# A change to a kernel

A Trainium2 kernel in raw Bass. Each change is traced through the code before it is run; then its result is given, and at the end why.

## The inputs

From the reference program:

~~~python
kernel_name = 'mk_flamingo_gated_d1_seqx_r4_92b591'
~~~

The reference program's inputs, by name, type and shape:

~~~text
x: float32 [8, 100, 1024]
ctx_4096: float32 [8, 361, 1024]
g_xattn: float32 [1]
g_ffn: float32 [1]
L0_ffn_W_gate: float32 [1024, 8]
L0_ffn_b_gate: float32 [8]
L0_ffn_W_e: float32 [8, 1024, 1024]
L0_ffn_b_e: float32 [8, 1024]
~~~

## The kernel

This version passes the check below. Parts that the changes do not touch are left out, as marked.

~~~python
from contextlib import ExitStack
import concourse.bass as bass
from concourse import mybir
F32 = mybir.dt.float32
F32R = mybir.dt.float32r
F16 = mybir.dt.float16
I32 = mybir.dt.int32
ALU = mybir.AluOpType
ACT = mybir.ActivationFunctionType
AX = mybir.AxisListType
P = 128
EPS = 1e-5
TOP_K = 2
# ... lines 14 to 18 left out
def gated_block(nc, x, ctx_rows, ctx_cols, g_xattn, g_ffn, w_gate, b_gate, w_e, b_e, out):
    B, Q, D = x.shape
    KV = ctx_rows.shape[1]
    E = w_gate.shape[2]
# ... lines 23 to 28 stand in the diff
    LAST = len(KV_T) - 1
    HALF_TOK = HALF_B * Q
# ... lines 31 to 34 left out
    assert out.shape[0] == N_TOK + 2 * P and H == D and E == KD == B and N_TOK < FAR
    ORDER = [(0, 0), (1, 0), (0, 1), (1, 1)] + [(e, h) for e in range(2, E) for h in range(HALVES)]
    PLACE = {t: n for n, t in enumerate(ORDER)}
# ... lines 38 to 40 left out
    with es:
        def sem(name):
            return es.enter_context(nc.semaphore(name))
        def sb(name, shape, dt=F32):
            return es.enter_context(nc.sbuf_tensor(name, shape, dt))
        hn_rows = nc.dram_tensor("hn_rows", [N_TOK, D], F32, kind="Internal").ap()
        def region(plan):
            stack = ExitStack()
            made = [stack.enter_context(nc.sbuf_tensor(name, shape, dt)) for name, shape, dt in plan]
            return stack, made
        ident = sb("ident", [P, P])
        before = sb("before", [Q, Q], F16)
        ones = sb("ones", [Q, Q], F16)
# ... lines 54 to 60 stand in the diff
        spare_row = [sb(f"spare_row{h}", [P, 1]) for h in range(HALVES)]
        spare_shift = [sb(f"spare_shift{h}", [P, 1]) for h in range(HALVES)]
        seed_bits = sb("seed_bits", [Q, 2], I32)
        lower_e = sb("lower_e", [Q, E, E])
        zero = sb("zero", [P, 256])
        wg = sb("wg", [P, KD, E])
        bg = sb("bg", [P, E])
# ... lines 68 to 74 left out
        dst_token = sb("dst_token", [P, COLS], I32)
        idx_over = sb("idx_over", [P, 2], I32)
# ... lines 77 to 83 stand in the diff
        guess = [sb(f"guess{j}", [Q, 2]) for j in range(NEWTON)]
        guess_sq = sb("guess_sq", [Q, 2])
        inv_std = sb("inv_std", [Q, 2])
        shift = sb("shift", [Q, 2])
        neg_max = sb("neg_max", [Q, 1])
# ... lines 89 to 98 stand in the diff
        skip = sb("skip", [Q, E])
        slot_skip = sb("slot_skip", [Q, E])
        slot_of = sb("slot_of", [Q, E])
        picked = sb("picked", [Q, TOP_K, E])
        slot_i = sb("slot_i", [Q, TOP_K], I32)
        slot_col_i = sb("slot_col_i", [Q, TOP_K], I32)
        slot_row_i = sb("slot_row_i", [Q, TOP_K], I32)
        slot_col = sb("slot_col", [Q, TOP_K])
        slot_row = sb("slot_row", [Q, TOP_K])
        at_row = sb("at_row", [Q, TOP_K, P], F16)
        tok_col = sb("tok_col", [Q, TOP_K, COLS], F16)
# ... lines 110 to 118 left out
        wl = [sb("wl0", [P, KD, H], F32R), None]
        xg = [sb(f"xg{t}", [P, D]) for t in range(2)]
# ... lines 121 to 133 stand in the diff
        stack.close()
        stack, (raw1,) = region([("raw1", [P, KD, H], F32)])
# ... lines 136 to 139 left out
        bias = [sb(f"bias{t}", [P, H]) for t in range(2)]
        over_rows = sb("over_rows", [P, D])
        xh_over = sb("xh_over", [P, KD, P], F32R)
        xl_over = sb("xl_over", [P, KD, P], F32R)
        raw = [raw0, raw1]
        kT = [kT0, kT1]
# ... lines 146 to 159 stand in the diff
        def y_ps(n):
# ... lines 161 to 166 stand in the diff
        s_x0 = [sem(f"x0_loaded{h}") for h in range(2)]
        s_x = [sem(f"x_loaded{b}") for b in range(1, B)]
        s_kT = [[sem(f"kT_loaded{p}{h}") for h in range(2)] for p in range(2)]
        s_ctx = [[sem(f"ctx_loaded{p}{h}") for h in range(2)] for p in range(2)]
        s_raw = [[sem(f"raw_loaded{p}_{k}") for k in range(KD)] for p in range(2)]
# ... lines 172 to 174 left out
        s_qn = sem("qn_ready")
        s_hn = sem("hn_ready")
# ... lines 177 to 182 stand in the diff
        s_pT = sem("probs_turned")
# ... lines 184 to 193 stand in the diff
        s_sum = sem("chosen_summed")
        s_count = sem("counts_ready")
# ... lines 196 to 243 left out
        def _(sp):
            def load_x(b):
                sp.dma_start(x_all[:, b, :], x[b, :, :]).then_inc(s_x[b - 1], 16)
            def load_keys(b):
                for h in range(2):
                    ks = slice(h * KD // 2, (h + 1) * KD // 2)
                    sp.dma_start(kT[b % 2][:, ks, :], ctx_cols[b, :, ks, :]).then_inc(s_kT[b % 2][h], 16)
            def load_weights(e, k):
                sp.dma_start(raw[e % 2][:, k, :], w_e[e, k * P:(k + 1) * P, :]).then_inc(s_raw[e % 2][k], 16)
            def load_bias(e):
# ... lines 254 to 259 stand in the diff
            load_x(2)
            load_x(3)
            sp.wait_ge(s_scores, 1)
            load_keys(2)
            load_x(4)
            for b in range(2, B):
                if b + 1 < B:
                    sp.wait_ge(s_scores, b)
# ... lines 268 to 272 left out
            sp.wait_ge(s_pT, B)
            for k in range(KD):
                load_weights(1, k)
            sp.wait_ge(s_hn, B)
            sp.wait_ge(s_hstore, 16 * B)
            load_bias(0)
            load_bias(1)
            for e in range(2, E):
                for k in range(KD):
                    sp.wait_ge(s_wfree, KD * (e - 2) + k + 1)
                    load_weights(e, k)
                sp.wait_ge(s_yev, PLACE[e - 2, 1] + 1)
                load_bias(e)
        @block.tensor
# ... lines 287 to 301 stand in the diff
                    mm = nc.tensor.matmul(score_ps, qT[:, k, :], kT[b % 2][:, k, :], start=(k == 0), stop=(k == KD - 1))
# ... lines 303 to 346 stand in the diff
                    mm = nc.tensor.matmul(rank_ps, ones[:, :], chosen_sum[b // HALF_B][:, :], start=False, stop=True)
                mm.then_inc(s_rank, 1)
            def counts(half):
                pe.wait_ge(s_sum, HALF_B * (half + 1))
                nc.tensor.matmul(count_ps, ones[:, :], chosen_sum[half][:, :], start=True, stop=True
                                 ).then_inc(s_count, 1)
            def slots(b):
                pe.wait_ge(s_tok_col, b + 1)
                if b == HALF_B:
                    pe.wait_ge(s_tokens, 1)
                for c in range(TOP_K):
                    mm = nc.tensor.matmul(slot_ps, at_row[:, c, :], tok_col[:, c, :], start=(b % HALF_B == 0 and c == 0),
                                          stop=(b % HALF_B == HALF_B - 1 and c == TOP_K - 1))
                mm.then_inc(s_slots, 1)
            def turn_rows(into, rows):
                for k in range(KD):
                    mm = nc.tensor.transpose(into[:, k * P:(k + 1) * P], rows[:, k * P:(k + 1) * P], ident[:, :])
# ... lines 364 to 369 stand in the diff
                    pe.wait_ge(s_xl, n)
                turn_rows(xT_ps(n), xg[n % 2]).then_inc(s_xT, 1)
            HH, HL, LH = 0, 1, 2
            def multiply(high, low, p, k, into, products, first, last):
                for c in products:
                    rows, weights = ((high, wh[p]), (high, wl[p]), (low, wh[p]))[c]
                    for n in range(2):
                        mm = nc.tensor.matmul(into[:, n * HB:(n + 1) * HB], rows[:, k, :],
                                              weights[:, k, n * HB:(n + 1) * HB],
                                              start=(k == 0 and c == first), stop=(k == KD - 1 and c == last))
                return mm
            def tile(n, k, products=(HH, HL, LH), last=LH):
                return multiply(xh[n % 2], xl[n % 2], ORDER[n][0] % 2, k, y_ps(n), products, HH, last)
            def turn_over(over_before, j):
                pe.wait_ge(o_gath, 16 * (over_before + j) + 16)
                turn_rows(ps[1], over_rows).then_inc(o_xT, 1)
            def multiply_over(e, over_before, j):
# ... lines 387 to 389 left out
                for k in range(KD):
                    mm = multiply(xh_over, xl_over, e % 2, k, over_ps, (HH, HL, LH), HH, LH)
                mm.then_inc(o_mm, 1)
# ... lines 393 to 396 left out
            def overflow(e, over, over_before):
                with pe.If(over > 0):
                    multiply_over(e, over_before, 0)
                    with pe.If(over > 1):
                        with pe.Fori(1, OVER) as j:
                            with pe.If(over > j):
                                turn_over(over_before, j)
                                multiply_over(e, over_before, j)
# ... lines 405 to 457 stand in the diff
                if k == 3:
                    turn_tile(2)
# ... lines 460 to 463 left out
            mm.then_inc(s_mm, 1)
            for n in range(2, N_TILES):
# ... lines 466 to 475 left out
                for k in range(KD):
                    if half == 0:
                        pe.wait_ge(s_wl, KD * e + k + 1)
                    mm = tile(n, k)
                    if half == 1:
                        mm.then_inc(s_wfree, 1)
# ... lines 482 to 486 left out
                if half == 0:
                    mm.then_inc(s_mm, 1)
        @block.scalar
        def _(act):
            def normalise(dst, b, column_no, done):
                nc.scalar.activation(dst[:, :], x_all[:, b, :], ACT.Identity, bias=shift[:, column_no:column_no + 1],
                                     scale=inv_std[:, column_no:column_no + 1]).then_inc(done, 1)
            def normalise_query(b):
                act.wait_ge(s_xn, b + 1)
                if b > 0:
                    act.wait_ge(s_qT, 2 * b)
                normalise(qn, b, 1, s_qn)
# ... lines 499 to 525 stand in the diff
                nc.scalar.activation(wh[e % 2][:, k, :], raw[e % 2][:, k, :], ACT.Copy).then_inc(s_wh, 1)
            def split_rows(high, turned):
                return nc.scalar.activation(high[:, :, :].rearrange("p k m -> p (k m)"), turned[:, :], ACT.Copy)
            def split_tile(n):
                act.wait_ge(s_xT, n + 1)
                if n >= 2:
                    wait_multiplied(act, n - 2)
                split_rows(xh[n % 2], xT_ps(n)).then_inc(s_xh, 1)
# ... lines 534 to 539 left out
            def split_over(over_before, j):
                act.wait_ge(o_xT, over_before + j + 1)
                split_rows(xh_over, ps[1]).then_inc(o_xh, 1)
            def load_values(b):
                first, rows = KV_T[LAST]
# ... lines 545 to 572 stand in the diff
                    load_values(s + 1)
            normalise_hidden(B - 2)
# ... lines 575 to 588 stand in the diff
            over, over_before = overs(act, 0)
            with act.If(over > 0):
                split_over(over_before, 0)
            for n in range(2, N_TILES):
# ... lines 593 to 601 left out
                for k in early:
                    split_weights(w, k)
                if n + 1 < N_TILES:
                    split_tile(n + 1)
# ... lines 606 to 609 left out
                for k in late:
                    split_weights(w, k)
        @block.vector
        def _(dve):
            steps = [0]
            def link(ins):
                steps[0] += 1
                ins.then_inc(s_dve, 1)
                dve.wait_ge(s_dve, steps[0])
            def measure(b, column_no, h):
                nc_rows = x_all[:, b, h * 512:(h + 1) * 512]
                return nc.vector.bn_stats(stats[:, column_no, h, :], nc_rows)
            def measure_query(b):
                if b > 0:
                    dve.wait_ge(s_x[b - 1], 16)
                for h in range(2):
                    if b == 0:
                        dve.wait_ge(s_x0[h], 16)
                    last = measure(b, 1, h)
                return last
            def norm(call, last, first_col, end_col):
# ... lines 631 to 639 stand in the diff
                link(nc.vector.tensor_tensor(guess[0][:, cols].bitcast(I32), half_bits[:, cols], seed_bits[:, cols],
                                             ALU.add))
                for j in range(NEWTON):
                    r0 = guess[j][:, cols]
                    r1 = guess[j + 1][:, cols] if j + 1 < NEWTON else inv_std[:, cols]
                    link(nc.vector.tensor_tensor(guess_sq[:, cols], r0, r0, ALU.mult))
                    link(nc.vector.tensor_tensor(guess_sq[:, cols], guess_sq[:, cols], neg_half[:, cols], ALU.mult))
                    if j == NEWTON - 1 and call > 0:
                        dve.wait_ge(s_qn, min(call, B))
                        if call > 3:
# ... lines 650 to 662 stand in the diff
                    dve.wait_ge(s_tanh, 1)
                link(nc.vector.reciprocal(inv_sum[:, :], prob_sum[:, :]))
                nc.vector.tensor_tensor(coef[:, :], inv_sum[:, :], tgx[0:Q, :], ALU.mult).then_inc(s_coef, 1)
# ... lines 666 to 671 stand in the diff
                dve.wait_ge(s_h, b + 1)
            def measure_hidden(b):
# ... lines 674 to 692 stand in the diff
                if half == 1:
                    nc.vector.scalar_tensor_tensor(out=slot_skip[:, :], in0=rank_ps, scalar=float(P), in1=skip[:, :],
                                                   op0=ALU.is_ge, op1=ALU.mult)
                nc.vector.tensor_tensor(slot_of[:, :], rank_ps, expert_base[half][:, :], ALU.add
                                        ).then_inc(s_rank_read, 1)
                dve.wait_ge(s_rank_read, b + 1)
                if half == 1:
                    link(nc.vector.tensor_tensor(slot_of[:, :], slot_of[:, :], slot_skip[:, :], ALU.add))
                link(nc.vector.tensor_tensor(picked[:, :, :], slot_of[:, :].unsqueeze(1).to_broadcast([Q, TOP_K, E]),
                                             onehot[:, :, :], ALU.mult))
                with nc.allow_low_precision(reason="whole numbers below 2**13"):
                    link(nc.vector.tensor_reduce(slot_i[:, :], picked[:, :, :], AX.X, ALU.add))
                nc.vector.tensor_scalar(slot_col_i[:, :], slot_i[:, :], 7, None, ALU.logical_shift_right)
                link(nc.vector.tensor_scalar(slot_row_i[:, :], slot_i[:, :], P - 1, None, ALU.bitwise_and))
                nc.vector.tensor_copy(slot_col[:, :], slot_col_i[:, :])
                link(nc.vector.tensor_copy(slot_row[:, :], slot_row_i[:, :]))
                if b > 0:
                    dve.wait_ge(s_slots, b)
                for c in range(TOP_K):
                    nc.vector.tensor_scalar(at_row[:, c, :], iota_slot[:, :], slot_row[:, c:c + 1], None, ALU.is_equal)
                    last = nc.vector.tensor_scalar(tok_col[:, c, :], iota_col[:, :], slot_col[:, c:c + 1],
                                                   tok_far[:, b:b + 1], ALU.is_equal, ALU.mult)
                last.then_inc(s_tok_col, 1)
                if b % HALF_B == 0:
                    nc.vector.tensor_copy(chosen_sum[half][:, :], chosen[:, :]).then_inc(s_sum, 1)
                else:
                    dve.wait_ge(s_sum, b)
                    nc.vector.tensor_tensor(chosen_sum[half][:, :], chosen_sum[half][:, :], chosen[:, :], ALU.add
                                            ).then_inc(s_sum, 1)
            def name_tokens(half):
                dve.wait_ge(s_slots, HALF_B * (half + 1))
# ... lines 724 to 736 left out
                nc.vector.scalar_tensor_tensor(out=some(dst_token), in0=some(acc), scalar=spare_row[half][:, 0:1],
                                               in1=some(is_used), op0=ALU.add, op1=ALU.add).then_inc(s_tokens, 1)
# ... lines 739 to 741 left out
            def fill_table():
# ... lines 743 to 751 left out
                link(nc.vector.tensor_reduce(over_b[:, :], over_m[:, :, :], AX.X, ALU.add))
                nc.vector.tensor_copy(tile_table[:, 1, :], over_b[:, :]).then_inc(s_table, 1)
            def split_weights(e, k):
                dve.wait_ge(s_wh, KD * e + k + 1)
                nc.vector.tensor_tensor(wl[e % 2][:, k, :], raw[e % 2][:, k, :], wh[e % 2][:, k, :], ALU.subtract
                                        ).then_inc(s_wl, 1)
            def split_rows(low, high, turned):
                return nc.vector.tensor_tensor(low[:, :, :].rearrange("p k m -> p (k m)"), turned[:, :],
                                               high[:, :, :].rearrange("p k m -> p (k m)"), ALU.subtract)
            def split_tile(n):
                dve.wait_ge(s_xh, n + 1)
                split_rows(xl[n % 2], xh[n % 2], xT_ps(n)).then_inc(s_xl, 1)
            def finish(banks, e, dst, evacuated, n, ready):
                nc.vector.tensor_tensor(dst[:, :], banks[:, :], bias[e % 2][:, :], ALU.add).then_inc(evacuated, 1)
                dve.wait_ge(evacuated, n)
                nc.vector.tensor_scalar(dst[:, :], dst[:, :], 0.0, tgf_half[:, 0:1], ALU.max, ALU.mult
# ... lines 768 to 778 left out
            def split_over(over_before, j):
                dve.wait_ge(o_xh, over_before + j + 1)
                split_rows(xl_over, xh_over, ps[1]).then_inc(o_xl, 1)
            def evacuate_over(e, over_before, j):
                n = over_before + j
                dve.wait_ge(o_mm, n + 1)
# ... lines 785 to 803 stand in the diff
                    last = measure_query(s + 2)
                if s >= 1:
# ... lines 806 to 829 stand in the diff
            dve.wait_ge(s_hn, B)
            dve.wait_ge(s_tgf, 1)
# ... lines 832 to 837 left out
            for n in range(2, N_TILES):
# ... lines 839 to 852 left out
                for k in early:
                    split_weights(w, k)
                if n + 1 < N_TILES:
                    split_tile(n + 1)
# ... lines 857 to 860 left out
                for k in late:
                    split_weights(w, k)
            evacuate(N_TILES - 1)
        @block.gpsimd
        def _(pool):
            made = [0]
            g = nc.gpsimd
            def link(ins):
                made[0] += 1
                ins.then_inc(s_const0, 1)
            def count_up(t, pattern, base, channel):
                link(g.iota(t, pattern, base=base, channel_multiplier=channel, allow_small_or_imprecise_dtypes=True))
            link(g.memset(ident[:, :], 0.0))
            link(g.memset(before[:, :], 1.0))
            link(g.memset(lower_e[:, :, :], 1.0))
            link(g.iota(seed_bits[:, :], [[0, 2]], base=SEED_BITS, channel_multiplier=0))
            pool.wait_ge(s_const0, made[0])
            link(g.affine_select(out=ident[:, :], in_=ident[:, :], compare_op=ALU.not_equal, fill=1.0, base=0,
                                 pattern=[[-1, P]], channel_multiplier=1))
            link(g.affine_select(out=before[:, :], in_=before[:, :], compare_op=ALU.is_gt, fill=0.0, base=0,
                                 pattern=[[1, Q]], channel_multiplier=-1))
            link(g.affine_select(out=lower_e[:, :, :], in_=lower_e[:, :, :], compare_op=ALU.is_gt, fill=0.0, base=0,
# ... lines 883 to 889 stand in the diff
                count_up(expert_base[h][:, :], [[TILES_E * P, E]], h * (TILES_E - 1) * P, 0)
                count_up(spare_row[h][:, :], [[0, 1]], N_TOK + h * P, 1)
                count_up(spare_shift[h][:, :], [[0, 1]], FAR - N_TOK - h * P, -1)
            count_up(own_row[:, :], [[0, 1]], 0, 1)
            count_up(own_shift[:, :], [[0, 1]], FAR, -1)
            count_up(tok_far[:, :], [[Q, B]], -FAR, 1)
            pool.wait_ge(s_const0, made[0])
# ... lines 897 to 903 stand in the diff
            def store_normed(b):
                pool.wait_ge(s_hn, b + 1)
                g.dma_start(hn_rows[b * Q:(b + 1) * Q, :], hn[:, :]).then_inc(s_hnstore, 16)
            def gather(dst, idx, done, rows=hn_rows):
                g.indirect_dma_start(dst[:, :], None, rows, bass.IndirectOffsetOnAxis(idx, 0)).then_inc(done, 16)
# ... lines 909 to 914 left out
            def add_rows(rows, idx, added):
                g.indirect_dma_start(out, bass.IndirectOffsetOnAxis(idx, 0), rows[:, :], None,
                                     compute_op=ALU.add).then_inc(added, 16)
# ... lines 918 to 956 left out
            for s in range(1, B + 2):
                if s >= 2:
                    store_normed(s - 2)
                if s == 3:
# ... lines 961 to 967 stand in the diff
                    gather_tile(1)
# ... lines 969 to 993 left out
_INS = ["x", "ctx_4096", "g_xattn", "g_ffn", "L0_ffn_W_gate", "L0_ffn_b_gate", "L0_ffn_W_e", "L0_ffn_b_e"]
def kernel(**inputs):
    import numpy as np
# ... lines 997 to 1000 left out
    def give(name, a):
        a = np.ascontiguousarray(a)
        arrays[f"in_{name}"] = a
        args.append(nc.dram_tensor(f"in_{name}", a.shape, mybir.dt.from_np(a.dtype), kind="ExternalInput").ap())
    for name in _INS:
        a = np.asarray(inputs[name])
        if name == "L0_ffn_W_gate":
            a = a.reshape(-1, P, a.shape[1]).transpose(1, 0, 2)
# ... lines 1009 to 1015 stand in the diff
    r = run_bass_kernel_spmd(nc, [arrays], core_ids=[0])
    return r.results[0]["out_rows"][:b * q].reshape(b, q, d)
~~~

## The check

Each version is built for the chip and then run in the instruction-level simulator with its race detector on. The run must end, and the outputs must be finite and agree with the reference within bounds. A version can fail by a data race, a semaphore race, a deadlock, NaN or inf, wrong values, a read of memory that it has not written, or a refusal by the build. The simulator fills memory that was never written with NaN and refuses most reads of bytes that still belong to an earlier tile.

## Change 1, to the kernel above

~~~diff
--- before.py
+++ after.py
@@ -23,6 +23,8 @@
     H = w_e.shape[2]
     KD = D // P
     HB = H // 2
+    QE = Q + E
+    KVE = KV + E
     N_TOK = B * Q
     HALF_B = B // HALVES
     KV_T = [(a, min(P, KV - a)) for a in range(0, KV, P)]
@@ -54,7 +56,9 @@
         iota_slot = sb("iota_slot", [Q, P], F16)
         iota_col = sb("iota_col", [Q, COLS], F16)
         expert_base = [sb(f"expert_base{h}", [Q, E]) for h in range(HALVES)]
-        choice_no = sb("choice_no", [Q, TOP_K, E])
+        expert_no = sb("expert_no", [Q, TOP_K, E])
+        ones_f = sb("ones_f", [P, Q])
+        gate_sum = sb("gate_sum", [Q, E])
         tok_far = sb("tok_far", [Q, B])
         own_row = sb("own_row", [P, 1])
         own_shift = sb("own_shift", [P, 1])
@@ -77,7 +81,8 @@
         slot_acc = sb("slot_acc", [P, COLS])
         is_used = sb("is_used", [P, COLS])
         stats = sb("stats", [Q, 2, 2, 6])
-        mean_var = sb("mean_var", [Q, 2, 2])
+        mean_var = [sb(f"mean_var{r}", [Q, 2, 2]) for r in range(4)]
+        std = [sb(f"std{r}", [Q, 1]) for r in range(2)]
         var_eps = sb("var_eps", [Q, 2])
         neg_half = sb("neg_half", [Q, 2])
         half_bits = sb("half_bits", [Q, 2], I32)
@@ -89,10 +94,13 @@
         prob_sum = sb("prob_sum", [Q, 1])
         inv_sum = sb("inv_sum", [Q, 1])
         coef = sb("coef", [Q, 1])
+        from_query = [sb(f"from_query{r}", [Q, E]) for r in range(2)]
+        from_both = sb("from_both", [Q, E])
+        centred = sb("centred", [Q, E])
+        mean_gap = sb("mean_gap", [Q, 1])
         logit = sb("logit", [Q, E])
-        above = sb("above", [Q, E, E])
-        tied = sb("tied", [Q, E, E])
-        place = sb("place", [Q, E])
+        top = sb("top", [Q, E])
+        top_no = sb("top_no", [Q, E], mybir.dt.uint32)
         onehot = sb("onehot", [Q, TOP_K, E])
         chosen = sb("chosen", [Q, E], F16)
         chosen_sum = [sb(f"chosen_sum{h}", [Q, E], F16) for h in range(HALVES)]
@@ -121,13 +129,12 @@
         xh = [sb(f"xh{t}", [P, KD, P], F32R) for t in range(2)]
         xl = [sb(f"xl{t}", [P, KD, P], F32R) for t in range(2)]
         hn = sb("hn", [Q, D])
-        hnT = sb("hnT", [P, KD, Q])
         stack, (kT0, kT1, qT, probs, _) = region([
-            ("kT0", [P, KD, KV], F32), ("kT1", [P, KD, KV], F32), ("qT", [P, KD, Q], F32),
-            ("probs", [Q, KV], F32), ("gap0", [P, (32768 - 2 * KD * KV * 4 - KD * Q * 4 - KV * 4 - 32) // 4], F32)])
+            ("kT0", [P, KD, KVE], F32), ("kT1", [P, KD, KVE], F32), ("qT", [P, KD, QE], F32),
+            ("probs", [QE, KV], F32), ("gap0", [P, (32768 - 2 * KD * KVE * 4 - KD * QE * 4 - KV * 4 - 32) // 4], F32)])
         stack2, (ctx0, ctx1, probsT, qn, _) = region([
-            ("ctx0", [P, len(KV_T), D], F32), ("ctx1", [P, len(KV_T), D], F32), ("probsT", [P, len(KV_T), Q], F32),
-            ("qn", [Q, D], F32), ("gap1", [P, (32768 - 2 * len(KV_T) * D * 4 - len(KV_T) * Q * 4 - D * 4 - 32) // 4], F32)])
+            ("ctx0", [P, len(KV_T), D], F32), ("ctx1", [P, len(KV_T), D], F32), ("probsT", [P, len(KV_T), QE], F32),
+            ("qn", [Q, D], F32), ("gap1", [P, (32768 - 2 * len(KV_T) * D * 4 - len(KV_T) * QE * 4 - D * 4 - 32) // 4], F32)])
         stack3, (x_all,) = region([("x_all", [Q, B, D], F32)])
         stack3.close()
         stack2.close()
@@ -146,14 +153,13 @@
         ctx_t = [ctx0, ctx1]
         ps = [es.enter_context(nc.psum_tensor(f"ps{j}", [P, 2 * 512], F32)) for j in range(4)]
         att_ps = ps[0][0:Q, 0:D]
-        hT_ps = [ps[1][:, 0:512], ps[1][:, 512:1024]]
-        logit_ps = ps[1][0:Q, 512 + 400:512 + 400 + E]
+        gate_ps = ps[1][0:Q, 512:512 + E]
         qT_ps = [ps[2][:, 0:512], ps[1][:, 0:512]]
-        score_ps = ps[2][0:Q, 512:512 + KV]
+        score_ps = ps[2][0:QE, 512:512 + KVE]
         slot_ps = ps[3][:, 0:COLS]
-        probsT_ps = ps[3][:, 512:512 + len(KV_T) * Q]
-        rank_ps = ps[3][0:Q, 512 + 304:512 + 304 + E]
-        count_ps = ps[3][0:Q, 512 + 320:512 + 320 + E]
+        probsT_ps = ps[3][:, 512:512 + len(KV_T) * QE]
+        rank_ps = ps[3][0:Q, 512 + 328:512 + 328 + E]
+        count_ps = ps[3][0:Q, 512 + 344:512 + 344 + E]
         over_ps = ps[0]
         def xT_ps(n):
             return ps[(2, 0)[n]] if n < 2 else ps[1]
@@ -161,6 +167,10 @@
             return ps[(2, 0)[n]] if n < 2 else ps[3 if n % 2 == 0 else 2]
         s_const0 = sem("const_filled")
         s_const = sem("const_ready")
+        s_gate = sem("gate_loaded")
+        s_gate_sum = sem("gate_summed")
+        s_gate_read = sem("gate_sum_read")
+        s_gate_q = sem("gate_among_queries")
         s_params = sem("params_loaded")
         s_tanh = sem("tanh_ready")
         s_tgf = sem("tgf_half_ready")
@@ -177,6 +187,7 @@
         s_qT = sem("q_turned")
         s_qTe = sem("qT_ready")
         s_scores = sem("scores_ready")
+        s_keys = sem("key_parts_ready")
         s_negmax = sem("neg_max_ready")
         s_probs = sem("probs_ready")
         s_coef = sem("coef_ready")
@@ -184,10 +195,7 @@
         s_pTe = sem("probsT_ready")
         s_att = sem("attention_ready")
         s_h = sem("h_ready")
-        s_hT = sem("hn_turned")
-        s_hTe = sem("hnT_ready")
-        s_logit_ps = sem("logits_multiplied")
-        s_logit = sem("logits_read")
+        s_from_query = sem("query_part_read")
         s_chosen = sem("chosen_ready")
         s_rank = sem("ranks_ready")
         s_rank_read = sem("ranks_read")
@@ -254,6 +262,7 @@
                 sp.dma_start(bias[e % 2][:, :], b_e[e, :].partition_broadcast(P)).then_inc(s_bias[e % 2], 16)
             for h in range(2):
                 sp.dma_start(x_all[:, 0, h * 512:(h + 1) * 512], x[0, :, h * 512:(h + 1) * 512]).then_inc(s_x0[h], 16)
+            sp.dma_start(wg[:, :, :], w_gate).then_inc(s_gate, 16)
             load_keys(0)
             load_x(1)
             load_keys(1)
@@ -287,15 +296,22 @@
         def _(pe):
             def turn_queries(b):
                 pe.wait_ge(s_qn, b + 1)
-                if b >= 3:
-                    pe.wait_ge(s_hTe, 2 * (b - 2))
                 for g in range(2):
                     for j in range(4):
                         mm = nc.tensor.transpose(qT_ps[g][:, j * Q:(j + 1) * Q],
                                                  qn[:, (4 * g + j) * P:(4 * g + j + 1) * P], ident[0:Q, 0:Q])
                     mm.then_inc(s_qT, 1)
+            def sum_gate():
+                pe.wait_ge(s_gate, 16)
+                for k in range(KD):
+                    mm = nc.tensor.matmul(gate_ps, ones_f[:, :], wg[:, k, :], start=(k == 0), stop=(k == KD - 1))
+                mm.then_inc(s_gate_sum, 1)
             def scores(b):
                 pe.wait_ge(s_qTe, 2 * b + 2)
+                if b == 0:
+                    pe.wait_ge(s_gate_q, 1)
+                else:
+                    pe.wait_ge(s_from_query, b)
                 for k in range(KD):
                     if k % (KD // 2) == 0:
                         pe.wait_ge(s_kT[b % 2][k // (KD // 2)], 16 * (b // 2 + 1))
@@ -303,44 +319,33 @@
                 mm.then_inc(s_scores, 1)
             def turn_probs(b):
                 pe.wait_ge(s_probs, b + 1)
-                if b >= 3:
-                    pe.wait_ge(s_rank_read, b - 2)
+                if b >= 2:
+                    pe.wait_ge(s_rank_read, b - 1)
                 for a, (first, rows) in enumerate(KV_T):
-                    mm = nc.tensor.transpose(probsT_ps[0:rows, a * Q:(a + 1) * Q], probs[:, first:first + rows],
-                                             ident[0:Q, 0:Q])
+                    mm = nc.tensor.transpose(probsT_ps[0:rows, a * QE:(a + 1) * QE], probs[:, first:first + rows],
+                                             ident[0:QE, 0:QE])
                 mm.then_inc(s_pT, 1)
             def attend(b):
                 pe.wait_ge(s_pTe, b + 1)
                 if b > 0:
                     pe.wait_ge(s_h, b)
+                else:
+                    pe.wait_ge(s_gate_read, 1)
+                for a, (_, rows) in enumerate(KV_T):
+                    nc.tensor.matmul(gate_ps, probsT[0:rows, a, 0:Q], probsT[0:rows, a, Q:QE], start=(a == 0),
+                                     stop=(a == LAST))
                 for n in range(2):
                     for a, (_, rows) in enumerate(KV_T):
                         if n == 0 and a in (0, LAST):
                             pe.wait_ge(s_ctx[b % 2][a // LAST], 16 * (b // 2 + 1))
-                        mm = nc.tensor.matmul(att_ps[:, n * 512:(n + 1) * 512], probsT[0:rows, a, :],
+                        mm = nc.tensor.matmul(att_ps[:, n * 512:(n + 1) * 512], probsT[0:rows, a, 0:Q],
                                               ctx_t[b % 2][0:rows, a, n * 512:(n + 1) * 512],
                                               start=(a == 0), stop=(a == LAST))
                 mm.then_inc(s_att, 1)
-            def turn_hidden(b):
-                pe.wait_ge(s_hn, b + 1)
-                if b > 0:
-                    pe.wait_ge(s_logit, b)
-                for g in range(2):
-                    for j in range(4):
-                        mm = nc.tensor.transpose(hT_ps[g][:, j * Q:(j + 1) * Q],
-                                                 hn[:, (4 * g + j) * P:(4 * g + j + 1) * P], ident[0:Q, 0:Q])
-                    mm.then_inc(s_hT, 1)
-            def logits(b):
-                pe.wait_ge(s_hTe, 2 * b + 2)
-                if b == 0:
-                    pe.wait_ge(s_params, 64)
-                for k in range(KD):
-                    mm = nc.tensor.matmul(logit_ps, hnT[:, k, :], wg[:, k, :], start=(k == 0), stop=(k == KD - 1))
-                mm.then_inc(s_logit_ps, 1)
             def ranks(b):
                 first = b % HALF_B == 0
                 pe.wait_ge(s_chosen, b + 1)
-                pe.wait_ge(s_pTe, min(b + 3, B))
+                pe.wait_ge(s_pTe, min(b + 2, B))
                 mm = nc.tensor.matmul(rank_ps, before[:, :], chosen[:, :], start=True, stop=first)
                 if not first:
                     pe.wait_ge(s_sum, b)
@@ -364,6 +369,8 @@
                 return mm
             def turn_tile(n):
                 pe.wait_ge(s_gath[n % 2], 16 * (n // 2 + 1))
+                if n == 0:
+                    pe.wait_ge(s_from_query, B)
                 if n == 1:
                     pe.wait_ge(s_h, B)
                 if n >= 3:
@@ -405,53 +412,40 @@
                         pe.nop()
                     pe.nop()
             pe.wait_ge(s_const, 1)
+            sum_gate()
             turn_queries(0)
             for s in range(B):
                 scores(s)
-                if s >= 3:
-                    ranks(s - 3)
-                    if s == HALF_B + 3:
+                if s >= 2:
+                    ranks(s - 2)
+                    if s == HALF_B + 2:
                         counts(0)
-                if s >= 2:
-                    turn_hidden(s - 2)
                 if s >= 1:
                     attend(s - 1)
                 if s + 1 < B:
                     turn_queries(s + 1)
+                turn_probs(s)
                 if s >= 2:
-                    logits(s - 2)
-                turn_probs(s)
-                if s >= 3:
-                    slots(s - 3)
+                    slots(s - 2)
             turn_tile(0)
-            ranks(B - 3)
-            turn_hidden(B - 2)
+            ranks(B - 2)
             attend(B - 1)
-            logits(B - 2)
-            slots(B - 3)
             pe.wait_ge(s_wl, KD)
             pe.wait_ge(s_xl, 1)
             for k in range(KD):
                 mm = tile(0, k)
                 if k == 1:
                     turn_tile(1)
-                if k == 3:
-                    ranks(B - 2)
-                    turn_hidden(B - 1)
+                    slots(B - 2)
                 if k == 4:
-                    logits(B - 1)
-                if k == 5:
-                    slots(B - 2)
-                if k == 6:
                     ranks(B - 1)
             mm.then_inc(s_mm, 1)
+            slots(B - 1)
+            counts(1)
             pe.wait_ge(s_xl, 2)
             for k in range(KD):
                 pe.wait_ge(s_wh, KD + k + 1)
                 tile(1, k, (HH, LH), None)
-                if k == 1:
-                    slots(B - 1)
-                    counts(1)
             for k in range(KD):
                 pe.wait_ge(s_wl, KD + k + 1)
                 mm = tile(1, k, (HL,), HL)
@@ -499,27 +493,32 @@
             def normalise_hidden(b):
                 act.wait_ge(s_xn, b + 4)
                 if b > 0:
-                    act.wait_ge(s_hT, 2 * b)
                     act.wait_ge(s_hnstore, 16 * b)
                 normalise(hn, b, 0, s_hn)
-            def evacuate_turned(b, turned, banks, dst, done):
+            def evacuate_query(b):
                 for g in range(2):
-                    act.wait_ge(turned, 2 * b + g + 1)
-                    nc.scalar.activation(dst[:, 4 * g:4 * g + 4, :].rearrange("p k q -> p (k q)"),
-                                         banks[g][:, 0:4 * Q], ACT.Copy).then_inc(done, 1)
+                    act.wait_ge(s_qT, 2 * b + g + 1)
+                    nc.scalar.activation(qT[:, 4 * g:4 * g + 4, 0:Q],
+                                         qT_ps[g][:, 0:4 * Q].rearrange("p (k q) -> p k q", q=Q), ACT.Copy
+                                         ).then_inc(s_qTe, 1)
             def evacuate_probs(b):
                 act.wait_ge(s_pT, b + 1)
                 rows = KV_T[LAST][1]
-                nc.scalar.activation(probsT[:, 0:LAST, :].rearrange("p a q -> p (a q)"), probsT_ps[:, 0:LAST * Q],
+                nc.scalar.activation(probsT[:, 0:LAST, :].rearrange("p a q -> p (a q)"), probsT_ps[:, 0:LAST * QE],
                                      ACT.Copy)
-                nc.scalar.activation(probsT[0:rows, LAST, :], probsT_ps[0:rows, LAST * Q:(LAST + 1) * Q], ACT.Copy
+                nc.scalar.activation(probsT[0:rows, LAST, :], probsT_ps[0:rows, LAST * QE:(LAST + 1) * QE], ACT.Copy
                                      ).then_inc(s_pTe, 1)
             def exponentials(b):
+                act.wait_ge(s_scores, b + 1)
+                if b > 0:
+                    act.wait_ge(s_pT, b)
+                first = Q // 32 * 32
+                nc.scalar.activation(probs[first:QE, :], score_ps[first:QE, 0:KV], ACT.Copy).then_inc(s_keys, 1)
+                act.wait_ge(s_keys, b + 1)
                 act.wait_ge(s_negmax, b + 1)
                 if b > 0:
                     act.wait_ge(s_coef, b)
-                    act.wait_ge(s_pT, b)
-                nc.scalar.activation(probs[:, :], score_ps, ACT.Exp, bias=neg_max[:, :], accum_out=prob_sum[:, :]
+                nc.scalar.activation(probs[0:Q, :], score_ps[0:Q, 0:KV], ACT.Exp, bias=neg_max[:, :], accum_out=prob_sum[:, :]
                                      ).then_inc(s_probs, 1)
             def split_weights(e, k):
                 act.wait_ge(s_raw[e % 2][k], 16 * (e // 2 + 1))
@@ -545,28 +544,28 @@
                 act.dma_start(ctx_t[b % 2][:, 0:LAST, :], ctx_rows[b, 0:first, :].rearrange("(a p) d -> p a d", p=P)
                              ).then_inc(s_ctx[b % 2][0], 16)
                 act.dma_start(ctx_t[b % 2][0:rows, LAST, :], ctx_rows[b, first:KV, :]).then_inc(s_ctx[b % 2][1], 16)
+            act.wait_ge(s_gate, 16)
+            nc.scalar.activation(qT[:, :, Q:QE], wg[:, :, :], ACT.Copy).then_inc(s_gate_q, 1)
             normalise_query(0)
             load_values(0)
-            evacuate_turned(0, s_qT, qT_ps, qT, s_qTe)
+            evacuate_query(0)
             normalise_query(1)
             load_values(1)
-            act.wait_ge(s_params, 64)
+            act.wait_ge(s_params, 48)
             nc.scalar.activation(tgx[:, :], gx[:, :], ACT.Tanh).then_inc(s_tanh, 1)
             nc.scalar.activation(tgf[:, :], gf[:, :], ACT.Tanh).then_inc(s_tanh, 1)
             act.wait_ge(s_tanh, 2)
             nc.scalar.mul(tgf_half[:, :], tgf[:, :], 1.0 / TOP_K).then_inc(s_tgf, 1)
             for s in range(B):
+                if 1 <= s and s + 1 < B:
+                    normalise_query(s + 1)
                 if s >= 2:
                     normalise_hidden(s - 2)
-                if 1 <= s and s + 1 < B:
-                    normalise_query(s + 1)
                 exponentials(s)
                 for k in FIRST_CHUNKS.get(s, ()):
                     split_weights(0, k)
-                if s >= 2:
-                    evacuate_turned(s - 2, s_hT, hT_ps, hnT, s_hTe)
                 if s + 1 < B:
-                    evacuate_turned(s + 1, s_qT, qT_ps, qT, s_qTe)
+                    evacuate_query(s + 1)
                 evacuate_probs(s)
                 if 1 <= s and s + 1 < B:
                     act.wait_ge(s_att, s)
@@ -575,14 +574,11 @@
             for k in FIRST_CHUNKS[B]:
                 split_weights(0, k)
             split_tile(0)
-            evacuate_turned(B - 2, s_hT, hT_ps, hnT, s_hTe)
             act.wait_ge(s_att, B)
             split_weights(1, 0)
-            split_weights(1, 1)
+            split_tile(1)
             normalise_hidden(B - 1)
-            split_tile(1)
-            evacuate_turned(B - 1, s_hT, hT_ps, hnT, s_hTe)
-            for k in range(2, KD):
+            for k in range(1, KD):
                 split_weights(1, k)
             split_tile(2)
             act.wait_ge(s_table, 1)
@@ -631,9 +627,9 @@
                 cols = slice(first_col, end_col)
                 link(last)
                 for c in range(first_col, end_col):
-                    last = nc.vector.bn_aggr(mean_var[:, c, :], stats[:, c, :, :])
+                    last = nc.vector.bn_aggr(mean_var[call % 4][:, c, :], stats[:, c, :, :])
                 link(last)
-                link(nc.vector.tensor_scalar(var_eps[:, cols], mean_var[:, cols, 1], EPS, None, ALU.add))
+                link(nc.vector.tensor_scalar(var_eps[:, cols], mean_var[call % 4][:, cols, 1], EPS, None, ALU.add))
                 nc.vector.tensor_scalar(neg_half[:, cols], var_eps[:, cols], -0.5, None, ALU.mult)
                 link(nc.vector.tensor_scalar(half_bits[:, cols], var_eps[:, cols].bitcast(I32), 1, -1,
                                              ALU.logical_shift_right, ALU.bitwise_xor))
@@ -650,13 +646,18 @@
                             dve.wait_ge(s_hn, call - 3)
                     link(nc.vector.scalar_tensor_tensor(out=r1, in0=guess_sq[:, cols], scalar=1.5, in1=r0,
                                                         op0=ALU.add, op1=ALU.mult))
-                nc.vector.scalar_tensor_tensor(out=shift[:, cols], in0=mean_var[:, cols, 0], scalar=-1.0,
+                nc.vector.scalar_tensor_tensor(out=shift[:, cols], in0=mean_var[call % 4][:, cols, 0], scalar=-1.0,
                                                in1=inv_std[:, cols], op0=ALU.mult, op1=ALU.mult).then_inc(s_xn, 1)
+                if end_col == 2:
+                    nc.vector.tensor_tensor(std[call % 2][:, :], var_eps[:, 1:2], inv_std[:, 1:2], ALU.mult)
             def row_max(b):
                 dve.wait_ge(s_scores, b + 1)
                 if b > 0:
                     dve.wait_ge(s_probs, b)
-                nc.vector.tensor_reduce(neg_max[:, :], score_ps, AX.X, ALU.max, negate=True).then_inc(s_negmax, 1)
+                nc.vector.tensor_reduce(neg_max[:, :], score_ps[0:Q, 0:KV], AX.X, ALU.max, negate=True).then_inc(s_negmax, 1)
+            def query_part(b):
+                nc.vector.tensor_scalar(from_query[b % 2][:, :], score_ps[0:Q, KV:KVE], std[b % 2][:, 0:1], None,
+                                        ALU.mult).then_inc(s_from_query, 1)
             def coefficient(b):
                 dve.wait_ge(s_probs, b + 1)
                 if b == 0:
@@ -666,6 +667,8 @@
             def add_attention(b):
                 dve.wait_ge(s_coef, b + 1)
                 dve.wait_ge(s_att, b + 1)
+                nc.vector.scalar_tensor_tensor(out=from_both[:, :], in0=gate_ps, scalar=coef[:, 0:1],
+                                               in1=from_query[b % 2][:, :], op0=ALU.mult, op1=ALU.add)
                 rows = x_all[:, b, :]
                 nc.vector.scalar_tensor_tensor(out=rows, in0=att_ps, scalar=coef[:, 0:1], in1=rows,
                                                op0=ALU.mult, op1=ALU.add).then_inc(s_h, 1)
@@ -674,19 +677,17 @@
                 measure(b, 0, 0)
                 return measure(b, 0, 1)
             def choose(b):
-                dve.wait_ge(s_logit_ps, b + 1)
-                other = logit[:, :].unsqueeze(1).to_broadcast([Q, E, E])
-                own = logit[:, :].unsqueeze(2).to_broadcast([Q, E, E])
-                nc.vector.tensor_tensor(logit[:, :], logit_ps, bg[0:Q, :], ALU.add).then_inc(s_logit, 1)
-                dve.wait_ge(s_logit, b + 1)
-                nc.vector.tensor_tensor(above[:, :, :], other, own, ALU.is_gt)
-                link(nc.vector.tensor_tensor(tied[:, :, :], other, own, ALU.is_equal))
-                link(nc.vector.tensor_tensor(tied[:, :, :], tied[:, :, :], lower_e[:, :, :], ALU.mult))
-                link(nc.vector.tensor_tensor(above[:, :, :], above[:, :, :], tied[:, :, :], ALU.add))
-                link(nc.vector.tensor_reduce(place[:, :], above[:, :, :], AX.X, ALU.add))
-                nc.vector.tensor_scalar(chosen[:, :], place[:, :], float(TOP_K), None, ALU.is_lt).then_inc(s_chosen, 1)
-                nc.vector.tensor_tensor(onehot[:, :, :], place[:, :].unsqueeze(1).to_broadcast([Q, TOP_K, E]),
-                                        choice_no[:, :, :], ALU.is_equal)
+                now, then = mean_var[(b + 3) % 4], mean_var[b % 4]
+                link(nc.vector.tensor_tensor(mean_gap[:, :], then[:, 1, 0:1], now[:, 0, 0:1], ALU.subtract))
+                link(nc.vector.scalar_tensor_tensor(out=centred[:, :], in0=gate_sum[:, :], scalar=mean_gap[:, 0:1],
+                                                    in1=from_both[:, :], op0=ALU.mult, op1=ALU.add))
+                link(nc.vector.scalar_tensor_tensor(out=logit[:, :], in0=centred[:, :], scalar=inv_std[:, 0:1],
+                                                    in1=bg[0:Q, :], op0=ALU.mult, op1=ALU.add))
+                link(nc.vector.max(out=top[:, :], in_=logit[:, :]))
+                link(nc.vector.max_index(out=top_no[:, :], in_max=top[:, :], in_values=logit[:, :]))
+                link(nc.vector.tensor_tensor(onehot[:, :, :], top_no[:, 0:TOP_K].unsqueeze(2).to_broadcast([Q, TOP_K, E]),
+                                             expert_no[:, :, :], ALU.is_equal))
+                nc.vector.tensor_tensor(chosen[:, :], onehot[:, 0, :], onehot[:, 1, :], ALU.add).then_inc(s_chosen, 1)
             def locate(b):
                 half = b // HALF_B
                 dve.wait_ge(s_rank, b + 1)
@@ -785,19 +786,20 @@
                 finish(over_ps, e, over_rows, o_yev, n + 2, o_y)
             dve.wait_ge(s_const, 1)
             norm(0, measure_query(0), 1, 2)
+            dve.wait_ge(s_gate_sum, 1)
+            nc.vector.tensor_copy(gate_sum[:, :], gate_ps).then_inc(s_gate_read, 1)
             norm(1, measure_query(1), 1, 2)
             for s in range(B):
-                if s == HALF_B + 3:
+                if s == HALF_B + 2:
                     name_tokens(0)
-                if s >= 3:
-                    choose(s - 3)
                 row_max(s)
+                query_part(s)
                 if s >= 1:
                     coefficient(s - 1)
-                if s >= 3:
-                    if s == HALF_B + 3:
+                if s >= 2:
+                    if s == HALF_B + 2:
                         count_first_half()
-                    locate(s - 3)
+                    locate(s - 2)
                 for k in FIRST_CHUNKS.get(s, ()):
                     split_weights(0, k)
                 if s + 2 < B:
@@ -806,24 +808,21 @@
                     add_attention(s - 1)
                     last = measure_hidden(s - 1)
                 norm(s + 2, last, 0 if s >= 1 else 1, 2 if s + 2 < B else 1)
-            choose(B - 3)
+                if s >= 1:
+                    choose(s - 1)
             coefficient(B - 1)
             for k in FIRST_CHUNKS[B]:
                 split_weights(0, k)
             split_tile(0)
-            locate(B - 3)
+            locate(B - 2)
             add_attention(B - 1)
             norm(B + 2, measure_hidden(B - 1), 0, 1)
-            choose(B - 2)
-            split_weights(1, 0)
-            locate(B - 2)
+            choose(B - 1)
             split_tile(1)
-            choose(B - 1)
-            split_weights(1, 1)
             locate(B - 1)
             name_tokens(1)
             fill_table()
-            for k in range(2, KD):
+            for k in range(KD):
                 split_weights(1, k)
             split_tile(2)
             dve.wait_ge(s_hstore, 16 * B)
@@ -883,7 +882,8 @@
                                  pattern=[[1, E], [-1, E]], channel_multiplier=0))
             link(g.memset(ones[:, :], 1.0))
             link(g.memset(zero[:, :], 0.0))
-            count_up(choice_no[:, :, :], [[1, TOP_K], [0, E]], 0, 0)
+            count_up(expert_no[:, :, :], [[0, TOP_K], [1, E]], 0, 0)
+            link(g.memset(ones_f[:, :], 1.0))
             count_up(iota_slot[:, :], [[1, P]], 0, 0)
             count_up(iota_col[:, :], [[1, COLS]], 0, 0)
             for h in range(HALVES):
@@ -897,7 +897,6 @@
             pool.nop().then_inc(s_const, 1)
             for p, t in ((g_xattn, gx), (g_ffn, gf), (b_gate, bg)):
                 g.dma_start(t[:, :], p.partition_broadcast(P)).then_inc(s_params, 16)
-            g.dma_start(wg[:, :, :], w_gate).then_inc(s_params, 16)
             def store_hidden(b):
                 pool.wait_ge(s_h, b + 1)
                 g.dma_start(out[b * Q:(b + 1) * Q, :], x_all[:, b, :]).then_inc(s_hstore, 16)
@@ -961,7 +960,7 @@
                     for t in range(HALVES):
                         rows = out[N_TOK + t * P:N_TOK + (t + 1) * P, :].rearrange("p (a d) -> p a d", d=256)
                         g.dma_start(rows, zero[:, :].unsqueeze(1).to_broadcast([P, D // 256, 256])).then_inc(s_zero, 16)
-                if s == HALF_B + 3:
+                if s == HALF_B + 2:
                     pool.wait_ge(s_tokens, 1)
                     pool.wait_ge(s_hnstore, 16 * HALF_B)
                     gather_tile(0)
@@ -1009,7 +1008,10 @@
         give(name, a)
         if name == "ctx_4096":
             b, kv, d = a.shape
-            give("ctx_cols", a.transpose(0, 2, 1).reshape(b, d // P, P, kv).transpose(0, 2, 1, 3))
+            cols = a.transpose(0, 2, 1).reshape(b, d // P, P, kv).transpose(0, 2, 1, 3)
+            gate = np.asarray(inputs["L0_ffn_W_gate"])
+            gate = np.broadcast_to(gate.reshape(-1, P, gate.shape[1]).transpose(1, 0, 2), cols.shape[:3] + gate.shape[1:])
+            give("ctx_cols", np.concatenate([cols, gate], axis=3))
     b, q, d = inputs["x"].shape
     out = nc.dram_tensor("out_rows", [b * q + 2 * P, d], F32, kind="ExternalOutput").ap()
     gated_block(nc, *args, out)
~~~

### Trace

1. The hunks, in diff order.
- Sizes: `QE = Q + E`, `KVE = KV + E`.
- Constants: `choice_no` becomes `expert_no`; `ones_f` and `gate_sum` are new.
- `mean_var` becomes four buffers; `std` gets two.
- `from_query` (two), `from_both`, `centred`, `mean_gap`, `top` and `top_no` are new; `above`, `tied`, `place` go.
- `hnT` goes; kT, qT, probs and probsT widen; gaps shrink.
- PSUM: `gate_ps` in ps[1] bank 1; `score_ps` grows to [QE, KVE]; rank and count columns move by 24.
- Semaphores `s_gate`, `s_gate_sum`, `s_gate_read`, `s_gate_q`, `s_keys`, `s_from_query` come; `s_hT`, `s_hTe`, `s_logit_ps`, `s_logit` go.
- SP loads `wg`.
- PE: `sum_gate`, wider scores, a gate product in `attend`, no `turn_hidden`/`logits`; the rank pipeline is one trip shorter.
- ACT: key rows copied to probs, gate columns to qT, splits reordered.
- DVE: `query_part`, a new `choose`, a new order.
- Pool: constants, three parameter DMAs, gather one trip earlier.
- Host: gate columns appended to `ctx_cols`.

2. Algebra. `scores` gives qn·Wg in columns KV:KVE, and ctx·Wg in rows Q:QE. `attend` sums exp weights times ctx·Wg. The `std` value is (var+eps)·inv_std, so `from_query` is (x−mean_x)·Wg. Adding coef·gate, then `gate_sum`·(mean_x − mean_h), gives (h−mean_h)·Wg, and inv_std with `bg` finishes the logit. Sign: `mean_gap` is `then[:, 1, 0:1]` minus `now[:, 0, 0:1]`. Correct.

3. Sizes. The asserts give B = E = KD = 8. The rank offset rises by 24 = 3·8, consistent with three KV tiles. probsT_ps then needs 3·QE ≤ 328 columns if 3·Q ≤ 304 held before. In the second region, 24,576 bytes of ctx, probsT, qn and a gap still total 32,768 − 32. The gap formulas track the widened shapes in both regions. Host: `cols` is (b, P, KD, KV) and the gate (P, KD, E) broadcasts to its first three dimensions; concatenation gives KVE.

4. `wg` and `bg`. Both PE and ACT wait `s_gate` 16. `scores(0)` waits `s_gate_q` 1; later `evacuate_query` writes only 0:Q, so the gate columns stay. `choose` reads `bg` with no `s_params` wait, and the old one on PE is gone. Is it ordered? ACT waits `s_params` 48, which is all three DMAs, before the first tanh; `coefficient(0)` waits `s_tanh` 1 before any `choose`. Closed.

5. `gate_ps`. `sum_gate` writes bank 1 of ps[1]; DVE copies it and raises `s_gate_read`; `attend(0)` waits for that. `attend(b)` waits `s_h` b, raised by the instruction behind the `from_both` read; DVE is a strict FIFO. qT_ps[1] is bank 0 of ps[1]. `turn_tile(2)` overwrites ps[1] after `turn_tile(1)` waited `s_h` 8. Closed.

6. DVE buffers. Call b+3 writes `mean_var[(b+3) % 4]` column 0; column 1 of `mean_var[b % 4]` came from call b and is next overwritten by call b+4. For b=0: calls 3 and 0, buffers 3 and 0; for b=7: calls 10 and 7, buffers 2 and 3. `std[1]` from call 1 is read at s=1 after the links of `norm(2)`. `from_query[0]` from s=0 is read at s=1, behind `norm(2)`'s links; query 2 rewrites it at s=2. These reads stand behind linked completions.

7. `max` and `max_index` see E = 8 values and give 8. `top_no` is uint32 compared with fp32 `expert_no`; VectorE converts integers to fp32, exact here. `chosen` is read by PE after `s_chosen`; `choose(b)` rewrites it after `locate(b-1)` waited `s_rank` b. `onehot` is consumed in that same locate.

8. Rank bank, ps[3] bank 1. At s, `ranks(s-2)` waits `s_pTe` s, so ACT's reading of probs s−1 is finished. `turn_probs(s)` waits `s_rank_read` s−1, meaning `locate(s-2)` has read. At s=2: 2 and 1; at s=7: 7 and 6. `ranks(6)` waits `s_pTe` 8. `ranks(7)` follows `slots(6)`, which waits `s_tok_col` 7. `counts(0)` at s=6 waits `s_sum` 4, from `locate(3)` at s=5. Its DVE reader is left out, but is called ahead of `locate(4)`.

9. Deadlock? At s=5: `ranks(3)` needs `choose(3)`, end of DVE trip 4; `attend(4)` needs `s_h` 4, trip 4; `turn_queries(6)` needs `norm(6)`, trip 4; that needs `s_qn` 6 and `s_hn` 3, both ACT trip 4. `name_tokens(0)` at s=6 waits `s_slots` 4, from `slots(3)` at PE trip 5. Tail: `turn_tile(1)` needs `s_h` 8; DVE reaches `add_attention(7)` after `locate(6)`, whose `ranks(6)` precedes it on PE. `norm(10)` needs `s_hn` 7 from ACT's `normalise_hidden(6)`. `choose(7)` then frees `ranks(7)`; ACT's `split_tile(1)` precedes DVE's. No cycle.

10. Removed waits. `hn` is now read only by `store_normed`, and `s_hnstore` 16·b remains. qT_ps no longer shares with hT_ps; `s_qTe` 2b+2 in `scores(b)` guards its reuse. raw1 loads wait `s_pT` 8, after every read of kT, qT and probs.

11. probs. The key copy starts at partition `Q // 32 * 32`, waits `s_pT` b, and completes through `s_keys` before Exp overwrites 0:Q. Both writes precede `s_probs`, which `turn_probs` awaits. Closed. probsT rows beyond the last tile's `rows` are neither written nor read.

12. `score_ps` against PE: `scores(b)` waits `s_from_query` b, and `turn_probs(b-1)` already waited `s_probs` b; `turn_tile(0)` waits `s_from_query` 8. Now ACT against DVE: Exp waits only `s_negmax`, while `query_part` follows `row_max` on DVE. Both read ps[2] bank 1, partitions 0:Q, unordered. The key copy can also meet `row_max` in one quadrant if Q is not a multiple of 32. The Trainium skill's PSUM page counts reads against reads by two engines in one bank × quadrant as a collision on silicon. No bytes are written in either pair, so there is no memory conflict in the data sense; whether the detector enforces the read–read bank rule cannot be read from the code. This stays open.

13. Weighing. Write–read, write–write, semaphore counts, space and algebra close. The sole exposed fault is the read–read overlap on `score_ps`; it would appear as a bank conflict if checked. The riskiest new write hazard, PE overwriting `score_ps` under `query_part`, is closed by `pe.wait_ge(s_from_query, b)`. A pass is the likelier outcome, with B the main alternative.

Verdict before the run: it passes the check (chance of passing: 68 in 100).

### Result

The version failed with a data race.

~~~text
PsumBankConflict: PSUM bank conflict (core 0): Activation READ(ps2) and the earlier DVE READ(ps2) both use PSUM bank 5, partitions 96-127, and nothing orders them: the earlier instruction is DVE instruction #39 and engine Activation is only synchronized with DVE instructions through #36.
Prior Instruction I-3867 : DVE TensorScalarPtr out=[dt.float32@from_query0_set:[[8, 100], [1, 8]]] in=[dt.float32@ps2_set+873:[[1024, 100], [1, 8]], dt.float32@std0_set:[[1, 100], [1, 1]]] op0=AluOpType.mult reverse0=False op1=AluOpType.bypass reverse1=False apply_transpose=False is_tensor_scalar_addr=False is_scalar_tensor_tensor=False is_tensor_tensor_scan=False negate_second_output=False  update:S[query_part_read]++1
Current Instruction I-3061 : ACT Activation wait:S[scores_ready]>=1 out=[dt.float32@probs_set+34656:[[361, 12], [1, 361]]] in=[dt.float32@ps2_set+98816:[[1024, 12], [1, 361]], 0, 1, 0] func=ActivationFunctionType.Copy  update:S[key_parts_ready]++1
~~~

## Trying a fix

Step 12 already found this pair. DVE #39 is `query_part`'s read of `score_ps`, partitions 0-99; the Activation read is `exponentials`' 12-partition key copy from partition 96. They share bank 5, partitions 96-127. Before the copy, ACT must wait for `query_part`, which also follows `row_max`; that covers the later Exp too.

~~~diff
--- before.py
+++ after.py
@@ -510,5 +510,5 @@
                                      ).then_inc(s_pTe, 1)
             def exponentials(b):
-                act.wait_ge(s_scores, b + 1)
+                act.wait_ge(s_from_query, b + 1)
                 if b > 0:
                     act.wait_ge(s_pT, b)
~~~

`s_from_query` b + 1 puts both ACT reads behind both DVE reads, and `query_part` itself follows `s_scores`. The next increment stands behind `row_max(b + 1)`, which waits for this trip's `s_probs`, so the count is safe and no cycle arises: `query_part(b)` needs only the previous Exp. No space changes. What remains is a later fault that this early stop hid, in the reordered tail, left-out lines or the numerics of the regrouped logits. Chance of passing: 80 in 100.

The patched version passed the check.

The run confirms that making the key copy wait for `s_from_query` b + 1 clears the conflict, and no hidden fault showed; the patched version was not run on a chip. It cures the fault: both DVE reads of `score_ps` now precede both ACT reads. It gives up the copy's overlap with them. "Step 12 already found this pair" is false: step 12 paired the copy with `row_max` and Exp with `query_part`. Nor does `query_part(b)` need "only the previous Exp": `s_scores` and `std` come first too.

## Why change 1 failed

The deciding rule is on the Trainium skill's PSUM page: two engines in one bank × quadrant at once collide, reads against reads included. In the kernel before, `row_max` was the only DVE read of `score_ps` shown, and Exp waited for `s_negmax`. Change 1 adds `query_part` on DVE and a key copy on ACT that waits only for `s_scores` and, from the second trip, `s_pT`; neither orders it behind this trip's DVE reads. A chip is exposed too: ScalarE-read with VectorE-read raised `PSUM_COLLISION` on 20/20 overlapping executes, mostly with wrong data. This kernel on a chip: not run.

The trace in hindsight. Step 12 reached the place and then left it open: "No bytes are written in either pair, so there is no memory conflict in the data sense". It cited the read-against-read rule, which makes the overlap a fault on silicon, but did not settle whether the detector holds to it. The run shows that it does. The reported pair, the copy with `query_part`, was not named.

The hedge "if Q is not a multiple of 32" needed no settling: the Exp pair shares rows 0:Q for every Q. `act.wait_ge(s_negmax, b + 1)` before Exp, with `query_part(s)` issued after `row_max(s)`, showed that pair open in trip 0 before the run. Step 12's "Exp waits only `s_negmax`" is false for the later trips: there Exp also waits for `s_coef` b, which `coefficient(b - 1)` raises behind `query_part(b)` on DVE, so that pair is ordered. The key copy comes before that wait and is open in every trip. Step 13 then ranked a fault open on the printed waits below a pass.

Step 3 credits the asserts with 8; they give only equality, and the value follows from the two 512-column halves with `KD = D // P`. No second fault was named, and the patched version passed with that one wait changed.

To carry over. When a change adds a second reader of a PSUM bank on another engine, check that a wait orders each pair of accesses by bank and 32-partition quadrant, reads against reads included. A semaphore raised by an earlier read does not cover a read placed after it on the same engine.
